# A change to a kernel

A Trainium2 kernel in Tile for eight cores. Each change is traced through the code before it is run; then its result is given, and at the end why.

## The inputs

From the reference program:

~~~python
kernel_name = 'mk_conv_preact_d2_conv_nchw64_r2_425499'
~~~

The reference program's inputs, by name, type and shape, before any split over the cores:

~~~text
x: bfloat16 [16, 32, 128, 128]
L0_conv_att_w1: bfloat16 [17, 32]
L0_conv_bn_gamma: bfloat16 [17]
L0_conv_bn_beta: bfloat16 [17]
L0_conv_att_w2: bfloat16 [4, 17]
L0_conv_weight: bfloat16 [4, 32, 1, 3, 3]
L0_conv_conv1_w: bfloat16 [32, 32]
L0_conv_conv1_b: bfloat16 [32]
L1_conv_w_hidden: bfloat16 [192, 32]
L1_conv_w_dw: bfloat16 [192, 1, 3, 3]
L1_conv_norm_w: bfloat16 [64]
L1_conv_norm_b: bfloat16 [64]
L1_conv_w_out: bfloat16 [32, 64]
~~~

## The kernel

This version passes the check below.

~~~python
import numpy as np
import ml_dtypes
import concourse.bass as bass
import concourse.tile as tile
from concourse import mybir
from concourse.libnrt import (
    PhysicalAddress,
    get_dma_mask_from_physical,
    logical_to_physical_core_id,
)
F32 = mybir.dt.float32
BF16 = mybir.dt.bfloat16
AF = mybir.ActivationFunctionType
ALU = mybir.AluOpType
AX = mybir.AxisListType
GN_EPS = 1e-5
LN_EPS = 1e-5
BN_EPS = 1e-5
def input_shard_spec():
    return {"x": (("core_a", "core_b", "hbm"), None, None, None)}
def _dft_tables():
    py, px = np.meshgrid(np.arange(8), np.arange(8), indexing="ij")
    aq, ak, ci = [], [], []
    done = set()
    for ky in range(8):
        for kx in range(8):
            if (ky, kx) in done:
                continue
            done.add((ky, kx))
            done.add(((-ky) % 8, (-kx) % 8))
            th = 2 * np.pi * (ky * py + kx * px) / 8
            re, im = np.cos(th).ravel(), -np.sin(th).ravel()
            if ky % 4 == 0 and kx % 4 == 0:
                aq.append(re)
                ak.append(re)
                ci.append(re / 64)
                continue
            aq += [re, im, re, im]
            ak += [re, im, im, re]
            ci += [2 * re / 64, -2 * re / 64, 2 * im / 64, 2 * im / 64]
    pad = 128 - len(aq)
    z = [np.zeros(64)] * pad
    return np.array(aq + z), np.array(ak + z), np.array(ci + z)
def _constants():
    aq, ak, ci = _dft_tables()
    fq = np.concatenate([aq.T, aq.T], 0)
    fk = np.concatenate([ak.T, ak.T], 0)
    blk = np.kron(np.eye(2), np.ones((64, 64)))
    cent = np.eye(128) - blk / 64
    ones = np.kron(np.eye(2), np.ones((64, 32))) / 64
    bf = np.concatenate([fq, fk, ci, cent, ones, np.eye(128)], 1)
    sel = np.kron(np.ones((4, 4)), np.eye(32)) / 4
    f32 = np.concatenate([sel, np.eye(128)], 1)
    return bf.astype(ml_dtypes.bfloat16), f32.astype(np.float32)
def kernel(tc, ins, outs):
    nc = tc.nc
    out = outs[0]
    x = ins["x"]
    cbf_np, cf_np = _constants()
    cbf_d = nc.inline_tensor(cbf_np, name="dft_consts")
    cf_d = nc.inline_tensor(cf_np, name="sel_consts")
    import contextlib
    import itertools
    with contextlib.ExitStack() as es:
        E = es.enter_context
        const = E(tc.tile_pool(name="const", bufs=1))
        big = E(tc.tile_pool(name="big", bufs=2))
        mid = E(tc.tile_pool(name="mid", bufs=2))
        work = E(tc.tile_pool(name="work", bufs=3))
        small = E(tc.tile_pool(name="small", bufs=2))
        psum = E(tc.tile_pool(name="ps", bufs=1, space=bass.MemoryType.PSUM))
        dram = E(tc.tile_pool(name="dram", bufs=1, space=bass.MemoryType.DRAM))
        turn = [0]
        def ps(bank=None):
            if bank is None:
                bank = turn[0]
                turn[0] = (bank + 1) % 8
            return psum.tile([128, 512], F32, name=f"ps{bank}", tag=f"ps{bank}")
        gath = dram.tile([16, 32, 128, 128], BF16, name="gath")
        x4 = [mid.tile([128, 4, 10, 128], BF16, name="x4", tag="x4") for _ in range(2)]
        cbf = const.tile([128, cbf_np.shape[1]], BF16, name="cbf")
        cf = const.tile([128, 256], F32, name="cf")
        XS, XR, XW = 32 * 128 * 128, 128, 128
        xa = x[:, :, :, :]
        def load_x4(b):
            t = x4[b]
            def rows(s, g, n, r, k):
                off = xa.offset + b * XS + (s * 32 + g * 8 - 1 + r) * XR
                return bass.AP(xa.tensor, off, [[8 * XR, n], [128 * XR, 32], [1, k * XW]])
            for s in (1, 2):
                nc.sync.dma_start(t[:, s].rearrange("p r w -> p (r w)"), rows(s, 0, 4, 0, 10))
            nc.sync.dma_start(t[32:128, 0].rearrange("p r w -> p (r w)"), rows(0, 1, 3, 0, 10))
            nc.sync.dma_start(t[0:32, 0, 1:10].rearrange("p r w -> p (r w)"), rows(0, 0, 1, 1, 9))
            nc.sync.dma_start(t[0:96, 3].rearrange("p r w -> p (r w)"), rows(3, 0, 3, 0, 10))
            nc.sync.dma_start(t[96:128, 3, 0:9].rearrange("p r w -> p (r w)"), rows(3, 3, 1, 0, 9))
        eps = const.tile([128, 1], F32, name="eps")
        nc.vector.memset(eps[:], GN_EPS)
        for t in x4:
            nc.vector.memset(t[0:32, 0, 0, :], 0.0)
            nc.vector.memset(t[96:128, 3, 9, :], 0.0)
        load_x4(0)
        aw1_b = const.tile([32, 17], BF16, name="aw1_b")
        nc.scalar.dma_start(cf[:], cf_d[:, :])
        nc.scalar.dma_start(aw1_b[:], ins["L0_conv_att_w1"].rearrange("h c -> c h"))
        nc.scalar.preload_act_table_set("natural_log_exp_and_others")
        wk_b = const.tile([32, 37], BF16, name="wk_b")
        c1_b = const.tile([32, 32], BF16, name="c1_b")
        aw2_b = const.tile([17, 6], BF16, name="aw2_b")
        def col(name):
            return ins[name].rearrange("(h a) -> h a", a=1)
        nc.gpsimd.dma_start(c1_b[:], ins["L0_conv_conv1_w"][:, :])
        nc.gpsimd.dma_start(
            wk_b[:, 0:36].rearrange("c (k t) -> c k t", k=4),
            ins["L0_conv_weight"].rearrange("k c a i j -> c k (a i j)"),
        )
        nc.gpsimd.dma_start(wk_b[:, 36:37], col("L0_conv_conv1_b"))
        nc.gpsimd.dma_start(aw2_b[:, 0:4], ins["L0_conv_att_w2"].rearrange("k h -> h k"))
        nc.gpsimd.dma_start(aw2_b[:, 4:5], col("L0_conv_bn_gamma"))
        nc.gpsimd.dma_start(aw2_b[:, 5:6], col("L0_conv_bn_beta"))
        load_x4(1)
        nc.sync.dma_start(cbf[:], cbf_d[:, :])
        wh = const.tile([96, 2, 32], BF16, name="wh")
        wd = const.tile([96, 2, 9], BF16, name="wd")
        wo_b = const.tile([32, 64], BF16, name="wo_b")
        nwb_b = const.tile([64, 2], BF16, name="nwb_b")
        nc.gpsimd.dma_start(wh[:], ins["L1_conv_w_hidden"].rearrange("(h o) c -> o h c", h=2))
        nc.gpsimd.dma_start(
            wd[:], ins["L1_conv_w_dw"].rearrange("(h o) a i j -> o h (a i j)", h=2)
        )
        nc.gpsimd.dma_start(wo_b[:], ins["L1_conv_w_out"][:, :])
        nc.gpsimd.dma_start(nwb_b[:, 0:1], col("L1_conv_norm_w"))
        nc.gpsimd.dma_start(nwb_b[:, 1:2], col("L1_conv_norm_b"))
        fq, fk = cbf[:, 0:128], cbf[:, 128:256]
        ci = cbf[:, 256:320]
        cent = cbf[:, 320:448]
        ones = cbf[:, 448:512]
        identb = cbf[:, 512:640]
        sel, ident = cf[:, 0:128], cf[:, 128:256]
        def f32_of(t, name):
            f = const.tile(list(t.shape), F32, name=name)
            nc.scalar.copy(f[:], t[:])
            return f
        def l0_params():
            c1r = const.tile([32, 4, 32], F32, name="c1r")
            nc.scalar.copy(c1r[:], c1_b[:].unsqueeze(1).to_broadcast([32, 4, 32]))
            p = ps(4)
            nc.tensor.matmul(
                p[:, 0:32], c1r[:].rearrange("o g c -> o (g c)"), ident[0:32, 0:32], start=True, stop=True
            )
            c1T = const.tile([128, 32], F32, name="c1T")
            nc.scalar.copy(c1T[:], p[:, 0:32])
            wkf = f32_of(wk_b, "wkf")
            p = ps(5)
            nc.tensor.matmul(p[:, 0:37], sel[0:32, :], wkf[:], start=True, stop=True)
            wk = const.tile([128, 37], F32, name="wk")
            nc.scalar.activation(wk[:], p[:, 0:37], AF.Copy, scale=4.0)
            aw1 = f32_of(aw1_b, "aw1")
            aw2 = const.tile([17, 6], F32, name="aw2")
            nc.scalar.activation(aw2[:, 0:4], aw2_b[:, 0:4], AF.Copy, scale=1.0 / 30.0)
            nc.scalar.activation(aw2[:, 4:5], aw2_b[:, 4:5], AF.Copy, scale=float(1.0 / np.sqrt(1.0 + BN_EPS)))
            nc.scalar.copy(aw2[:, 5:6], aw2_b[:, 5:6])
            return c1T, wk, aw1, aw2
        def l1_params():
            whs = const.tile([96, 2, 9, 32], BF16, name="whs")
            for h in range(2):
                nc.gpsimd.tensor_tensor(
                    whs[:, h],
                    wh[:, h, :].unsqueeze(1).to_broadcast([96, 9, 32]),
                    wd[:, h, :].unsqueeze(2).to_broadcast([96, 9, 32]),
                    op=ALU.mult,
                )
            w1 = const.tile([96, 3, 192], BF16, name="w1")
            for h in range(2):
                p = ps(4 + h)
                for dy in range(3):
                    nc.tensor.matmul(
                        p[0:96, dy * 96 : dy * 96 + 96],
                        whs[:, h, dy * 3 : dy * 3 + 3, :].rearrange("o j c -> o (j c)"),
                        identb[0:96, 0:96],
                        start=True,
                        stop=True,
                    )
                nc.scalar.copy(
                    w1[:, :, h * 96 : h * 96 + 96],
                    p[0:96, 0:288].rearrange("p (d o) -> p d o", d=3),
                )
            p = ps(6)
            for h in range(2):
                O = slice(h * 64, h * 64 + 64)
                nc.tensor.matmul(p[O, 0:32], wo_b[:], identb[0:32, 0:32], start=True, stop=True,
                                 tile_position=(0, h * 64), skip_group_check=True)
                nc.tensor.matmul(p[O, 32:34], identb[0:64, 0:64], nwb_b[:], start=True, stop=True,
                                 tile_position=(0, h * 64), skip_group_check=True)
            nwr = const.tile([128, 34], F32, name="nwr")
            nc.scalar.copy(nwr[:], p[:, 0:34])
            wn = const.tile([128, 64], BF16, name="wn")
            wb = const.tile([128, 64], BF16, name="wb")
            for i, t in enumerate((wn, wb)):
                nc.gpsimd.memset(t[:], 0.0)
                for h in range(2):
                    P = slice(h * 64, h * 64 + 64)
                    nc.scalar.activation(
                        t[P, h * 32 : h * 32 + 32], nwr[P, 0:32], AF.Copy, scale=nwr[P, 32 + i : 33 + i]
                    )
            return w1, wn, wb
        def gn_scalars(stats, tag, bias=None, bank=None):
            mv = small.tile([128, 2], F32, name="mv", tag=tag + "mv")
            nc.vector.bn_aggr(mv[:], stats[:])
            if bias is not None:
                nc.vector.tensor_tensor(mv[:, 0:1], mv[:, 0:1], bias, op=ALU.add)
            nc.vector.scalar_tensor_tensor(
                mv[:, 1:2], mv[:, 0:1], mv[:, 0:1], mv[:, 1:2], op0=ALU.mult, op1=ALU.add
            )
            p = ps(bank)
            nc.tensor.matmul(p[:, 0:2], sel, mv[:], start=True, stop=True)
            yield
            me = small.tile([128, 2], F32, name="me", tag=tag + "me")
            nc.vector.tensor_copy(me[:], p[:, 0:2])
            var = small.tile([128, 2], F32, name="var", tag=tag + "var")
            nc.vector.scalar_tensor_tensor(
                var[:, 0:1], me[:, 0:1], me[:, 0:1], me[:, 1:2], op0=ALU.mult, op1=ALU.subtract
            )
            r = small.tile([128, 2], F32, name="rn", tag=tag + "rn")
            nc.scalar.activation(var[:, 1:2], var[:, 0:1], AF.Ln, scale=-1.0, bias=eps[:])
            nc.scalar.activation(r[:, 0:1], var[:, 1:2], AF.Exp, scale=-0.5)
            yield
            nc.vector.scalar_tensor_tensor(
                r[:, 1:2], me[:, 0:1], -1.0, r[:, 0:1], op0=ALU.mult, op1=ALU.mult
            )
            return me, r
        def l0_stats(b):
            st = small.tile([128, 8, 6], F32, name="st0", tag="st0")
            def chunk(i):
                s, g = (1, 2, 0, 3)[i // 2], i % 2
                nc.vector.bn_stats(
                    st[:, i, :],
                    x4[b][:, s, 1 + 4 * g : 5 + 4 * g, :].rearrange("p r w -> p (r w)"),
                )
            return st, chunk
        def l0_xn():
            xn = mid.tile([128, 4, 10, 130], BF16, name="xn", tag="xn", bufs=2)
            nc.gpsimd.memset(xn[:, :, :, 0:1], 0.0)
            nc.gpsimd.memset(xn[:, :, :, 129:130], 0.0)
            return xn
        def l0_norm(b, xn, r, s, eng):
            eng.tensor_scalar(
                xn[:, s, :, 1:129], x4[b][:, s], r[:, 0:1], r[:, 1:2], op0=ALU.mult, op1=ALU.add
            )
            if s == 0:
                eng.memset(xn[0:32, 0, 0, :], 0.0)
            elif s == 3:
                eng.memset(xn[96:128, 3, 9, :], 0.0)
        def l0_weights(me, r, bank):
            pooled = small.tile([128, 1], F32, name="pooled", tag="pooled")
            nc.vector.scalar_tensor_tensor(
                pooled[:], me[:, 0:1], r[:, 0:1], r[:, 1:2], op0=ALU.mult, op1=ALU.add
            )
            p = ps(bank)
            nc.tensor.matmul(
                p[0:17, 0:128], aw1[:], pooled[0:32, :].to_broadcast([32, 128]), start=True, stop=True
            )
            ab = small.tile([17, 128], F32, name="att_ab", tag="att_ab")
            nc.scalar.activation(ab[:], p[0:17, 0:128], AF.Relu, scale=aw2[:, 4:5], bias=aw2[:, 5:6])
            sg = small.tile([128, 2], F32, name="sg", tag="sg")
            nc.scalar.activation(sg[:, 0:1], pooled[:], AF.Exp, scale=-1.0)
            yield
            p = ps(bank + 1)
            nc.tensor.matmul(p[:, 0:4], ab[:], aw2[:, 0:4], start=True, stop=True)
            yield
            mx = small.tile([128, 1], F32, name="att_mx", tag="att_mx")
            nc.vector.reduce_max(mx[:], p[:, 0:4], axis=AX.X, negate=True)
            ex = small.tile([128, 4], F32, name="att_ex", tag="att_ex")
            nc.scalar.activation(ex[:], p[:, 0:4], AF.Exp, bias=mx[:], accum_out=sg[:, 1:2])
            yield
            tap = small.tile([128, 9, 4], F32, name="tap", tag="tap")
            nc.vector.tensor_tensor(
                tap[:],
                wk[:, 0:36].rearrange("p (k t) -> p t k", k=4),
                ex[:].unsqueeze(1).to_broadcast([128, 9, 4]),
                op=ALU.mult,
            )
            nc.vector.scalar_tensor_tensor(
                sg[:, 0:1], sg[:, 0:1], 1.0, sg[:, 1:2], op0=ALU.add, op1=ALU.mult
            )
            agg = small.tile([128, 9], F32, name="agg", tag="agg")
            nc.vector.reduce_sum(agg[:], tap[:], axis=AX.X)
            nc.vector.reciprocal(sg[:, 0:1], sg[:, 0:1])
            w0 = small.tile([128, 9, 32], BF16, name="w0", tag="w0")
            nc.vector.scalar_tensor_tensor(
                w0[:],
                c1T[:].unsqueeze(1).to_broadcast([128, 9, 32]),
                sg[:, 0:1],
                agg[:].unsqueeze(2).to_broadcast([128, 9, 32]),
                op0=ALU.mult,
                op1=ALU.mult,
            )
            return w0
        def l0_conv(b, xn, half, pt):
            r0 = half * 4
            for t in (9, 0, 1, 2, 3, 4, 5, 6, 7, 8):
                ky, kx = divmod(t, 3)
                for g in range(4):
                    P = slice(g * 32, g * 32 + 32)
                    for s in range(4):
                        if t == 9:
                            w, src = identb[P, g * 32 : g * 32 + 32], x4[b][P, s, r0 + 1 : r0 + 5, :]
                        else:
                            w, src = w0s[b][P, t, :], xn[P, s, r0 + ky : r0 + ky + 4, kx : kx + 128]
                        nc.tensor.matmul(
                            pt[g][s * 32 : s * 32 + 32, :],
                            w,
                            src,
                            start=(t == 9),
                            stop=(t == 8),
                            tile_position=(g * 32, s * 32),
                        )
                yield
        def l0_out(half, pt, y4, g):
            r0 = g * 8 + half * 4
            nc.scalar.activation(
                y4[:, r0 : r0 + 4, 1:129],
                pt[g][:].rearrange("p (r w) -> p r w", r=4),
                AF.Identity,
                bias=wk[:, 36:37],
            )
        def new_y4():
            y4 = mid.tile([128, 32, 130], BF16, name="y4", tag="y4")
            nc.gpsimd.memset(y4[:, :, 0:1], 0.0)
            nc.gpsimd.memset(y4[:, :, 129:130], 0.0)
            return y4, small.tile([128, 8, 6], F32, name="st1", tag="st1")
        def new_y3():
            y3 = big.tile([96, 16, 130, 8], BF16, name="y3", tag="y3")
            nc.gpsimd.memset(y3[:, :, 0, :], 0.0)
            nc.gpsimd.memset(y3[:, :, 129, :], 0.0)
            return y3
        def l0_yn(y4, r, yn, d, q, n, eng):
            dst = yn[d][:, q * 4 : (q + n) * 4].rearrange("p k r x -> p r k x")
            c0 = d + q * 32
            src = y4[:, :, c0 : c0 + 32 * n].rearrange("p r (k x) -> p r k x", x=8)
            eng.tensor_scalar(dst, src, r[:, 0:1], r[:, 1:2], op0=ALU.mult, op1=ALU.add)
            if d == 0 and q == 0:
                eng.memset(yn[0][:, 0, :, 0:1], 0.0)
            elif d == 2 and q + n == 4:
                eng.memset(yn[2][:, 15, :, 7:8], 0.0)
        def l0_gather(yn, y3, d, q, n, eng):
            K = slice(q * 4, (q + n) * 4)
            for s in range(4):
                eng.dma_start(
                    y3[d * 32 : d * 32 + 32, K, 1 + s * 32 : 33 + s * 32, :],
                    yn[d][s * 32 : s * 32 + 32, K],
                )
        def new_yn():
            return [mid.tile([128, 16, 32, 8], BF16, name="yn", tag=f"yn{d}", bufs=1) for d in range(3)]
        bank = dict(q0=0, q1=1, k0=2, k1=3, inv=4, qk0=5, qk1=0, oc=1, v=6, fin=4, dp=7)
        def next_banks():
            b = dict(bank)
            bank.update(q0=b["qk0"], q1=b["qk1"], inv=b["oc"], qk0=b["v"], qk1=b["qk0"], oc=b["qk1"],
                        v=b["fin"], fin=b["oc"])
        class Step:
            def __init__(self, y3, y4, z, band, cg, half=None):
                self.y3, self.y4, self.z, self.band, self.cg, self.half = y3, y4, z, band, cg, half
                self.qk = work.tile([128, 8, 128], BF16, name="qk", tag="qk", bufs=3)
            def where(self, jj, h):
                if self.half is None:
                    return (2 * jj + h) * 32 + self.band * 8, self.cg * 4
                return (2 * self.half + h) * 32 + self.band * 8, self.cg * 8 + jj * 4
            def conv_qk(self, jj):
                p = ps(bank["qk0" if jj == 0 else "qk1"])
                for k in range(2):
                    for h in range(2):
                        r0, c0 = self.where(jj, h)
                        q = k * 2 + h
                        for dy in range(3):
                            for a in range(2):
                                nc.tensor.matmul(
                                    p[a * 64 : a * 64 + 64, q * 128 : q * 128 + 128],
                                    self.y3[:, c0 + k * 2 + a, r0 + dy : r0 + dy + 8, :].rearrange(
                                        "p r x -> p (r x)"
                                    ),
                                    w1[:, dy, 0:128],
                                    start=(dy == 0),
                                    stop=(dy == 2),
                                    tile_position=(0, a * 64),
                                    skip_group_check=True,
                                )
                nc.scalar.copy(
                    self.qk[:, jj * 4 : jj * 4 + 4, :], p[:].rearrange("p (q c) -> p q c", q=4)
                )
            def conv_v(self):
                p = ps(bank["v"])
                for dy in range(3):
                    for jj in range(2):
                        for h in range(2):
                            r0, c0 = self.where(jj, h)
                            src = self.y3[:, c0 : c0 + 4, r0 + dy : r0 + dy + 8, :]
                            nc.tensor.matmul(
                                p[h * 64 : h * 64 + 64, jj * 256 : jj * 256 + 256],
                                w1[:, dy, 128:192],
                                src.rearrange("p k r x -> p k (r x)"),
                                start=(dy == 0 and jj == 0),
                                stop=(dy == 2),
                                tile_position=(0, h * 64),
                                skip_group_check=True,
                            )
                self.v = work.tile([128, 512], BF16, name="v", tag="v", bufs=5)
                nc.scalar.copy(self.v[:], p[:])
            def dft(self):
                qp = [ps(bank["q0"]), ps(bank["q1"])]
                self.kp = [ps(bank["k0"]), ps(bank["k1"])]
                for i, (pp, f) in enumerate(((qp, fq), (self.kp, fk))):
                    for a in range(2):
                        P = slice(a * 64, a * 64 + 64)
                        nc.tensor.matmul(
                            pp[a][:].rearrange("p (q c) -> p q c", q=8),
                            f[P, :],
                            self.qk[P, :, i * 64 : i * 64 + 64],
                            start=True,
                            stop=True,
                            tile_position=(a * 64, 0),
                        )
                self.qh = work.tile([128, 2, 512], BF16, name="qh", tag="qh", bufs=2)
                for a in range(2):
                    nc.scalar.copy(self.qh[:, a, :], qp[a][:])
                self.prod = work.tile([128, 2, 512], BF16, name="prod", tag="prod", bufs=3)
            def products(self, a):
                nc.vector.tensor_tensor(
                    self.prod[:, a, :], self.kp[a][:], self.qh[:, a, :], op=ALU.mult
                )
            def inverse(self, eng=None):
                p = ps(bank["inv"])
                for jk in range(4):
                    for a in range(2):
                        c0 = jk * 128 + a * 64
                        for h in range(2):
                            h0 = jk * 128 + h * 64
                            nc.tensor.matmul(
                                p[h * 64 : h * 64 + 64, c0 : c0 + 64],
                                self.prod[:, a, h0 : h0 + 64],
                                ci,
                                start=True,
                                stop=True,
                                tile_position=(0, h * 64),
                                skip_group_check=True,
                            )
                self.ob = work.tile([128, 512], BF16, name="ob", tag="ob", bufs=3)
                if eng is None:
                    nc.vector.tensor_copy(self.ob[:], p[:])
                else:
                    eng.copy(self.ob[:], p[:])
            def center_halves(self, banks):
                oc = [ps(b) for b in banks]
                C = [slice(0, 256), slice(256, 512)]
                for i in range(2):
                    for h in range(2):
                        H = slice(h * 64, h * 64 + 64)
                        nc.tensor.matmul(oc[i][H, 0:256], cent[:, H], self.ob[:, C[i]], start=True, stop=True,
                                         tile_position=(0, h * 64), skip_group_check=True)
                for i in range(2):
                    nc.scalar.activation(self.sq[:, C[i]], oc[i][:, 0:256], AF.Square)
                for i in range(2):
                    nc.vector.tensor_tensor(self.g[:, C[i]], oc[i][:, 0:256], self.v[:, C[i]], op=ALU.mult)
            def center(self, split=None):
                self.sq = work.tile([128, 512], BF16, name="sq", tag="sq", bufs=3)
                self.g = work.tile([128, 512], BF16, name="g", tag="g", bufs=3)
                if split:
                    self.center_halves(split)
                    return
                oc = ps(bank["oc"])
                for h in range(2):
                    H = slice(h * 64, h * 64 + 64)
                    nc.tensor.matmul(oc[H], cent[:, H], self.ob[:], start=True, stop=True,
                                     tile_position=(0, h * 64), skip_group_check=True)
                nc.scalar.activation(self.sq[:], oc[:], AF.Square)
                nc.vector.tensor_tensor(self.g[:], oc[:], self.v[:], op=ALU.mult)
            def project(self):
                self.project_sums()
                self.rstd()
            def project_sums(self):
                self.fin = ps(bank["fin"])
                self.dp = ps(bank["dp"])
                for dst, w, src in (
                    (self.dp[:, 0:256], wb[:], self.v),
                    (self.dp[:, 256:512], ones, self.sq),
                    (self.fin[:, 0:256], wn[:], self.g),
                ):
                    for jj in range(2):
                        O = slice(jj * 64, jj * 64 + 64)
                        nc.tensor.matmul(
                            dst[O], w, src[:, jj * 256 : jj * 256 + 256],
                            start=True, stop=True, tile_position=(0, jj * 64), skip_group_check=True,
                        )
            def half_mms(self, dst, *terms):
                O = slice(self.cg * 64, self.cg * 64 + 64)
                for m, (w, src) in enumerate(terms):
                    d = dst[O] if len(src.shape) == 2 else dst[O].rearrange("p (k r x) -> p k r x", k=8, r=8)
                    nc.tensor.matmul(d, w, src, start=m == 0, stop=m == len(terms) - 1,
                                     tile_position=(0, O.start), skip_group_check=True)
            def half_gated(self, dst):
                self.half_mms(dst, (wn[:], self.g[:]))
            def half_squares(self, dst):
                self.half_mms(dst, (ones, self.sq[:]))
            def half_rest(self, dst):
                b0, c0, P = self.band * 8, 1 + self.cg * 64, slice(self.half * 64, self.half * 64 + 64)
                res = self.y4[:, b0 : b0 + 8, c0 : c0 + 64].rearrange("p r (k x) -> p k r x", x=8)
                self.half_mms(dst, (wb[:], self.v[:]), (identb[:, P], res))
            def half_z(self, t, rest):
                i, c0 = self.cg * 64, self.cg * 64
                P = slice(self.half * 64, self.half * 64 + 64)
                nc.vector.tensor_tensor(
                    self.z[P, :, c0 : c0 + 64].rearrange("p r (k x) -> p k r x", x=8),
                    t[i : i + 64].rearrange("p (k r x) -> p k r x", k=8, r=8),
                    rest[i : i + 64].rearrange("p (k r x) -> p k r x", k=8, r=8),
                    op=ALU.add,
                )
            def rstd(self):
                rs = work.tile([128, 256], F32, name="rs", tag="rs", bufs=3)
                nc.scalar.activation(rs[:], self.dp[:, 256:512], AF.Ln, bias=eps[:])
                nc.scalar.activation(rs[:], rs[:], AF.Exp, scale=-0.5)
                self.rs = rs
            def finish(self):
                t = work.tile([128, 256], F32, name="t", tag="t", bufs=3)
                nc.vector.tensor_tensor(t[:], self.fin[:, 0:256], self.rs[:], op=ALU.mult)
                nc.vector.tensor_tensor(t[:], t[:], self.dp[:, 0:256], op=ALU.add)
                b0, c0 = self.band * 8, self.cg * 32
                nc.gpsimd.tensor_tensor(
                    self.z[:, :, c0 : c0 + 32].rearrange("p r (k x) -> p k r x", k=4),
                    t[:].rearrange("p (k r x) -> p k r x", k=4, r=8),
                    self.y4[:, b0 : b0 + 8, 1 + c0 : 33 + c0].rearrange("p r (k x) -> p k r x", k=4),
                    op=ALU.add,
                )
        pieces = [(b, band, slice(0, 4)) for b in range(2) for band in range(4)]
        pieces[-1:] = [(1, 3, slice(0, 2)), (1, 3, slice(2, 4))]
        groups = [(2,), (4, 6), (1, 3), (5, 7)]
        few = [(i, j) for i in range(len(pieces) - 3, len(pieces)) for j in range(len(groups))]
        def rows_of(t, piece):
            return t.rearrange("o (s d r) w -> d s o (r w)", s=4, d=4)[piece[1], piece[2]]
        def send(cc, i, z):
            b, band, strips = piece = pieces[i]
            zf = z[:].rearrange("p r w -> p (r w)")
            for arm in tc.SwitchCoreId([mybir.EngineType.Pool, mybir.EngineType.SP]):
                rank = arm.logical % 8
                node0 = arm.logical - rank
                phys = [
                    logical_to_physical_core_id(node0 + r, arm.node_id_4, trn_type="TRN2")
                    for r in range(8)
                ]
                masks = [0] + [get_dma_mask_from_physical(phys[r], phys[0]) for r in range(1, 8)]
                by_group = (i, 0) in few
                if rank == 0:
                    if i == 0:
                        cc.wait_entry_barrier(synchronizes=[gath[:]])
                    queues = itertools.cycle([nc.sync, nc.gpsimd] if by_group else [nc.sync])
                    for k, dst in zip(range(strips.start, strips.stop), rows_of(out[b], piece)):
                        next(queues).dma_start(dst, zf[k * 32 : k * 32 + 32])
                    for j, ranks in enumerate(groups if by_group else [range(1, 8)]):
                        sem = cc.sems[len(pieces) - 3 + few.index((i, j)) if by_group else i]
                        n = sum(masks[r].bit_count() for r in ranks)
                        cc.wait_inc(sem, n, acquire=[rows_of(gath[2 * r + b], piece) for r in ranks])
                        for r in ranks:
                            next(queues).dma_start(
                                rows_of(out[2 * r + b], piece), rows_of(gath[2 * r + b], piece)
                            )
                else:
                    pa = PhysicalAddress.from_phys(phys[0], node_id=arm.node_id_4)
                    j = [rank in ranks for ranks in groups].index(True)
                    cc.remote_dma(
                        rows_of(gath[2 * rank + b], piece),
                        zf[strips.start * 32 : strips.stop * 32],
                        remote_sem=cc.sems[len(pieces) - 3 + few.index((i, j)) if by_group else i],
                        pid=pa.pnc,
                        routing_id=pa.rid,
                        dma_engine_mask=masks[rank],
                    )
        ET = mybir.EngineType
        with tc.manual_schedule(engines={ET.PE, ET.Activation, ET.DVE, ET.SP}):
            def run(gen, fill=lambda: None):
                try:
                    while True:
                        next(gen)
                        fill()
                except StopIteration as e:
                    return e.value
            def take(gen, n):
                for _ in range(n):
                    next(gen)
            ys = [new_y4(), new_y4()]
            y3s = [new_y3(), new_y3()]
            xns = [l0_xn(), l0_xn()]
            c1T, wk, aw1, aw2 = l0_params()
            st0, chunk0 = l0_stats(0)
            st1, chunk1 = l0_stats(1)
            for i in range(8):
                chunk0(i)
            todo = [lambda i=i: chunk1(i) for i in range(8)]
            def fill():
                if todo:
                    todo.pop(0)()
            w0s = {}
            def l0_half(b, half, bank, order):
                p = [ps(bank + g) for g in range(4)]
                conv = l0_conv(b, xns[b], half, p)
                next(conv)
                yield
                run(conv)
                for g, k in zip(range(4), order):
                    yield
                    l0_out(half, p, ys[b][0], g)
                    nc.vector.bn_stats(ys[b][1][:, half * 4 + k, :], p[k][:])
            gn = gn_scalars(st0, "g0", bank=6)
            next(gn)
            fill()
            next(gn)
            fill()
            me, r = run(gn)
            att = l0_weights(me, r, 4)
            next(att)
            l0_norm(0, xns[0], r, 3, nc.gpsimd)
            l0_norm(0, xns[0], r, 0, nc.vector)
            l0_norm(0, xns[0], r, 2, nc.vector)
            next(att)
            half0 = l0_half(0, 0, 0, (1, 0, 3, 2))
            next(half0)
            l0_norm(0, xns[0], r, 1, nc.vector)
            next(att)
            fill()
            w0s[0] = run(att)
            half1 = l0_half(0, 1, 4, (1, 0, 3, 2))
            next(half0)
            take(half1, 2)
            while todo:
                fill()
            gn = gn_scalars(st1, "g0", bank=0)
            next(gn)
            run(half0)
            next(gn)
            take(half1, 2)
            me, r1 = run(gn)
            att = l0_weights(me, r1, 1)
            for s in range(3):
                l0_norm(1, xns[1], r1, s, nc.gpsimd)
            run(half1)
            next(att)
            gn1 = gn_scalars(ys[0][1], "g1", bias=wk[:, 36:37], bank=3)
            next(gn1)
            l0_norm(1, xns[1], r1, 3, nc.vector)
            next(att)
            next(gn1)
            next(att)
            w1, wn, wb = l1_params()
            _, r = run(gn1)
            y4 = ys[0][0]
            yn = new_yn()
            l0_yn(y4, r, yn, 0, 0, 2, nc.vector)
            l0_gather(yn, y3s[0], 0, 0, 2, nc.sync)
            l0_yn(y4, r, yn, 1, 0, 2, nc.vector)
            l0_gather(yn, y3s[0], 1, 0, 2, nc.gpsimd)
            w0s[1] = run(att)
            half0 = l0_half(1, 0, 4, (1, 0, 3, 2))
            half1 = l0_half(1, 1, 0, (1, 0, 3, 2))
            take(half0, 2)
            take(half1, 2)
            l0_yn(y4, r, yn, 2, 0, 2, nc.vector)
            l0_gather(yn, y3s[0], 2, 0, 2, nc.sync)
            for d in range(3):
                l0_yn(y4, r, yn, d, 2, 2, nc.vector)
                l0_gather(yn, y3s[0], d, 2, 2, nc.gpsimd if d == 1 else nc.sync)
            run(half0)
            run(half1)
            y4, sty = ys[1]
            with tc.collective(
                replica_groups=[list(range(8))], shared_outs=[gath[:]], sems=len(pieces) - 3 + len(few)
            ) as cc:
                plan, zs = [], []
                for i, (b, band, strips) in enumerate(pieces):
                    zs.append(None)
                    if strips.stop - strips.start == 4:
                        plan += [(i, b, band, cg, None, cg == 3) for cg in range(4)]
                    else:
                        plan += [(i, b, band, cg, strips.start // 2, cg == 1) for cg in range(2)]
                steps = {}
                N = len(plan)
                def retire(n):
                    steps.pop(n).finish()
                    i, *_, done = plan[n]
                    if done:
                        send(cc, i, zs[i])
                for n in range(N):
                    i, b, band, cg, half, _ = plan[n]
                    if cg == 0:
                        zs[i] = zs[i - 1] if half == 1 else work.tile([128, 8, 128], BF16, name="z", tag="z", bufs=3)
                    new = steps[n] = Step(y3s[b], ys[b][0], zs[i], band, cg, half)
                    prev, old, last, done = (steps.get(n - k) for k in (1, 2, 3, 4))
                    if prev:
                        prev.dft()
                    if old:
                        old.inverse()
                    if done:
                        retire(n - 4)
                    if prev:
                        prev.products(0)
                        prev.products(1)
                    new.conv_qk(0)
                    new.conv_qk(1)
                    if n == N - 1:
                        break
                    if old:
                        old.center()
                    new.conv_v()
                    if last:
                        last.project()
                    next_banks()
                    if n == 0:
                        gn1 = gn_scalars(sty, "g1", bias=wk[:, 36:37], bank=bank["dp"])
                        next(gn1)
                        yn = new_yn()
                    if n == 1:
                        next(gn1)
                    if n == 2:
                        _, r = run(gn1)
                    if 2 <= n <= 13:
                        q, d = divmod(n - 2, 3)
                        l0_yn(y4, r, yn, d, q, 1, nc.vector)
                        if q % 2 == 1:
                            l0_gather(yn, y3s[1], d, q - 1, 2, nc.sync)
                free = [bank[k] for k in ("inv", "dp", "q1", "k0", "k1", "qk0", "q0")]
                def use(*names):
                    for k in names:
                        bank[k] = free.pop(0)
                    return [bank[k] for k in names]
                def pair_rs(e2):
                    rs = work.tile([128, 512], F32, name="rsh", tag="rsh", bufs=2)
                    nc.scalar.activation(rs[:], e2[:], AF.Ln, bias=eps[:])
                    nc.scalar.activation(rs[:], rs[:], AF.Exp, scale=-0.5)
                    return rs
                def pair_t(a, rs):
                    t = work.tile([128, 512], F32, name="th", tag="th", bufs=2)
                    nc.vector.tensor_tensor(t[:], a[:], rs[:], op=ALU.mult)
                    return t
                s0, s1, s2, s3 = (steps[N - 4 + k] for k in range(4))
                oc1 = use("oc")
                s1.center()
                (ba,), (be,) = use("fin"), use("dp")
                a, e2 = ps(ba), ps(be)
                s0.half_squares(e2)
                s0.half_gated(a)
                qs, ks = use("q0", "q1"), use("k0", "k1")
                s3.dft()
                s1.half_squares(e2)
                rs = pair_rs(e2)
                s3.products(0)
                s3.products(1)
                free += qs[0:1]
                inv2 = use("inv")
                s2.inverse()
                s1.half_gated(a)
                s3.conv_v()
                vb = [bank["v"]]
                rest = ps(oc1[0])
                s0.half_rest(rest)
                s1.half_rest(rest)
                t = pair_t(a, rs)
                s0.half_z(t, rest)
                free += qs[1:2]
                inv3 = use("inv")
                s3.inverse(nc.scalar)
                free += inv2
                oc2 = use("oc")
                s2.center()
                s3.center(ks)
                s1.half_z(t, rest)
                send(cc, len(pieces) - 2, s1.z)
                rest = ps(be)
                s2.half_rest(rest)
                s3.half_rest(rest)
                e2 = ps(inv3[0])
                s2.half_squares(e2)
                s3.half_squares(e2)
                rs = pair_rs(e2)
                a = ps(vb[0])
                s2.half_gated(a)
                s3.half_gated(a)
                t = pair_t(a, rs)
                s2.half_z(t, rest)
                s3.half_z(t, rest)
                send(cc, len(pieces) - 1, s3.z)
~~~

## The check

Each version is built for the chip and then run in the instruction-level simulator with its race detector on. The run must end, and the outputs must be finite and agree with the reference within bounds. A version can fail by a data race, a semaphore race, a deadlock, NaN or inf, wrong values, a read of memory that it has not written, or a refusal by the build. The simulator fills memory that was never written with NaN and refuses most reads of bytes that still belong to an earlier tile. Tile gives a tile its slot at its first write; tiles of one tag take their slots in the order in which the code first writes them, while other ready work may be reordered; a deadlock over slots is found when the kernel is built.

## Change 1, to the kernel above

~~~diff
--- before.py
+++ after.py
@@ -171,7 +171,7 @@
                 )
             w1 = const.tile([96, 3, 192], BF16, name="w1")
             for h in range(2):
-                p = ps(4 + h)
+                p = ps(6 + h)
                 for dy in range(3):
                     nc.tensor.matmul(
                         p[0:96, dy * 96 : dy * 96 + 96],
@@ -184,7 +184,7 @@
                     w1[:, :, h * 96 : h * 96 + 96],
                     p[0:96, 0:288].rearrange("p (d o) -> p d o", d=3),
                 )
-            p = ps(6)
+            p = ps(4)
             for h in range(2):
                 O = slice(h * 64, h * 64 + 64)
                 nc.tensor.matmul(p[O, 0:32], wo_b[:], identb[0:32, 0:32], start=True, stop=True,
@@ -242,13 +242,13 @@
             nc.gpsimd.memset(xn[:, :, :, 0:1], 0.0)
             nc.gpsimd.memset(xn[:, :, :, 129:130], 0.0)
             return xn
-        def l0_norm(b, xn, r, s, eng):
+        def l0_norm(b, xn, r, s, eng, lo=0, hi=10):
             eng.tensor_scalar(
-                xn[:, s, :, 1:129], x4[b][:, s], r[:, 0:1], r[:, 1:2], op0=ALU.mult, op1=ALU.add
-            )
-            if s == 0:
+                xn[:, s, lo:hi, 1:129], x4[b][:, s, lo:hi], r[:, 0:1], r[:, 1:2], op0=ALU.mult, op1=ALU.add
+            )
+            if s == 0 and lo == 0:
                 eng.memset(xn[0:32, 0, 0, :], 0.0)
-            elif s == 3:
+            elif s == 3 and hi == 10:
                 eng.memset(xn[96:128, 3, 9, :], 0.0)
         def l0_weights(me, r, bank):
             pooled = small.tile([128, 1], F32, name="pooled", tag="pooled")
@@ -598,14 +598,12 @@
             w0s = {}
             def l0_half(b, half, bank, order):
                 p = [ps(bank + g) for g in range(4)]
-                conv = l0_conv(b, xns[b], half, p)
-                next(conv)
-                yield
-                run(conv)
+                yield from l0_conv(b, xns[b], half, p)
                 for g, k in zip(range(4), order):
+                    l0_out(half, p, ys[b][0], g)
+                    if b == 0:
+                        nc.vector.bn_stats(ys[b][1][:, half * 4 + k, :], p[k][:])
                     yield
-                    l0_out(half, p, ys[b][0], g)
-                    nc.vector.bn_stats(ys[b][1][:, half * 4 + k, :], p[k][:])
             gn = gn_scalars(st0, "g0", bank=6)
             next(gn)
             fill()
@@ -623,44 +621,48 @@
             l0_norm(0, xns[0], r, 1, nc.vector)
             next(att)
             fill()
+            w1, wn, wb = l1_params()
             w0s[0] = run(att)
-            half1 = l0_half(0, 1, 4, (1, 0, 3, 2))
-            next(half0)
-            take(half1, 2)
             while todo:
                 fill()
-            gn = gn_scalars(st1, "g0", bank=0)
+            take(half0, 8)
+            gn = gn_scalars(st1, "g0", bank=4)
             next(gn)
-            run(half0)
+            take(half0, 1)
             next(gn)
+            half1 = l0_half(0, 1, 4, (1, 0, 3, 2))
+            take(half1, 4)
+            take(half0, 2)
+            me, r1 = run(gn)
+            att = l0_weights(me, r1, 0)
+            take(half0, 2)
+            next(att)
+            take(half1, 5)
+            next(att)
+            take(half1, 1)
+            for s in range(4):
+                l0_norm(1, xns[1], r1, s, nc.gpsimd, 0, 6)
+            for s in range(4):
+                l0_norm(1, xns[1], r1, s, nc.gpsimd, 6, 10)
+            next(att)
             take(half1, 2)
-            me, r1 = run(gn)
-            att = l0_weights(me, r1, 1)
-            for s in range(3):
-                l0_norm(1, xns[1], r1, s, nc.gpsimd)
+            w0s[1] = run(att)
             run(half1)
-            next(att)
-            gn1 = gn_scalars(ys[0][1], "g1", bias=wk[:, 36:37], bank=3)
+            half0 = l0_half(1, 0, 0, (1, 0, 3, 2))
+            take(half0, 2)
+            gn1 = gn_scalars(ys[0][1], "g1", bias=wk[:, 36:37], bank=7)
             next(gn1)
-            l0_norm(1, xns[1], r1, 3, nc.vector)
-            next(att)
+            take(half0, 8)
             next(gn1)
-            next(att)
-            w1, wn, wb = l1_params()
             _, r = run(gn1)
             y4 = ys[0][0]
             yn = new_yn()
-            l0_yn(y4, r, yn, 0, 0, 2, nc.vector)
-            l0_gather(yn, y3s[0], 0, 0, 2, nc.sync)
-            l0_yn(y4, r, yn, 1, 0, 2, nc.vector)
-            l0_gather(yn, y3s[0], 1, 0, 2, nc.gpsimd)
-            w0s[1] = run(att)
-            half0 = l0_half(1, 0, 4, (1, 0, 3, 2))
-            half1 = l0_half(1, 1, 0, (1, 0, 3, 2))
-            take(half0, 2)
-            take(half1, 2)
-            l0_yn(y4, r, yn, 2, 0, 2, nc.vector)
-            l0_gather(yn, y3s[0], 2, 0, 2, nc.sync)
+            for q in range(2):
+                for d in range(3):
+                    l0_yn(y4, r, yn, d, q, 1, nc.vector)
+                    l0_gather(yn, y3s[0], d, q, 1, nc.gpsimd if d == 1 else nc.sync)
+            half1 = l0_half(1, 1, 4, (1, 0, 3, 2))
+            take(half1, 10)
             for d in range(3):
                 l0_yn(y4, r, yn, d, 2, 2, nc.vector)
                 l0_gather(yn, y3s[0], d, 2, 2, nc.gpsimd if d == 1 else nc.sync)
@@ -709,19 +711,22 @@
                     if last:
                         last.project()
                     next_banks()
-                    if n == 0:
-                        gn1 = gn_scalars(sty, "g1", bias=wk[:, 36:37], bank=bank["dp"])
+                    if n < 2:
+                        for k in range(4 * n, 4 * n + 4):
+                            nc.vector.bn_stats(sty[:, k, :], y4[:, 4 * k : 4 * k + 4, 1:129])
+                    if n == 1:
+                        gn1 = gn_scalars(sty, "g1", bank=bank["dp"])
                         next(gn1)
                         yn = new_yn()
-                    if n == 1:
+                    if n == 2:
                         next(gn1)
-                    if n == 2:
+                    if n == 3:
                         _, r = run(gn1)
-                    if 2 <= n <= 13:
-                        q, d = divmod(n - 2, 3)
-                        l0_yn(y4, r, yn, d, q, 1, nc.vector)
-                        if q % 2 == 1:
-                            l0_gather(yn, y3s[1], d, q - 1, 2, nc.sync)
+                    if 4 <= n <= 9:
+                        for q, d in (divmod(2 * n - 8, 3), divmod(2 * n - 7, 3)):
+                            l0_yn(y4, r, yn, d, q, 1, nc.vector)
+                            if q % 2 == 1:
+                                l0_gather(yn, y3s[1], d, q - 1, 2, nc.sync)
                 free = [bank[k] for k in ("inv", "dp", "q1", "k0", "k1", "qk0", "q0")]
                 def use(*names):
                     for k in names:
~~~

### Trace

1. The hunks in diff order.
 - `l1_params` moves from banks 4, 5, 6 to banks 6, 7, 4.
 - `l0_norm` gains a row range `lo:hi`, and its border memsets depend on that range.
 - `l0_half` now yields after each of ten taps and after each of four outputs; `bn_stats` on PSUM runs only for `b == 0`.
 - The layer-0 sequence is reordered. `l1_params` runs before the first half finishes. Image-1 statistics use bank 4, attention 1 uses banks 0 and 1, `gn1` uses bank 7, image-1 half 0 uses banks 0-3 and half 1 uses banks 4-7.
 - The first gathers of image 0 are split per `q`.
 - In the main loop, image 1's `sty` is filled from `y4` at n = 0 and 1, its `gn1` moves to n = 1..3, and `l0_yn` runs two per trip for n = 4..9.

2. Generator counts. `l0_half` gives 10 conv yields plus 4 output yields, 14 in all. The first `half0` takes 1 + 8 + 1 + 2 + 2 = 14, so `next` never raises. The first `half1` takes 4 + 5 + 1 + 2 = 12 and `run(half1)` does the last two. For image 1, `half0` takes 2 + 8 and `half1` takes 10, and each ends under `run`. The suspended first `half0` has no work left after its fourth output, because its only remaining step is the return.

3. Banks in the opening part. PE, ACT, DVE and SP keep written order, so a tile whose first write precedes the last read of the same tag's earlier tile would be a slot deadlock. `l0_params` reads 4 and 5 at once. `gn` for image 0 writes 6, read by `nc.vector.tensor_copy(me[:], p[:, 0:2])` before `run(gn)` returns. Attention 0 writes 4, read by the `Relu` activation, then writes 5, read by `reduce_max` and the `Exp` in the `next(att)` before `l1_params`. `l1_params` then takes 6, 7 and 4: all earlier readers stand above it. Meanwhile `half0` holds 0-3 with only tap 9 done, and `l1_params` touches none of those.

4. Does the early `l1_params` need something not yet produced? It reads `wh`, `wd`, `wo_b`, `nwb_b` and `cbf`, all loaded before the schedule opens. The `whs` product on GpSimd feeds PE; GpSimd's earlier norm of strip 3 needs only `r` and `x4[0]`. Nothing in `whs` waits on a later PE instruction, so the chain runs forward.

5. Banks in the middle. `gn` for `st1` writes 4 after the `nwr` copy read it. `take(half0,1)` finishes tap 8. `next(gn)` copies bank 4 into `me`, and only then does `half1` open 4-7; its prior readers are the `me` copy for 4, the `ex` activation for 5, and the `w1` copies for 6 and 7. All precede it.

6. Attention 1 with bank 0. Outputs of `half0` come as g0 with stats of p[1], g1 with p[0], g2 with p[3], g3 with p[2]. Both `take(half0, 2)` calls stand before the first `next(att)`, so the matmul into `ps(0)` follows both readers of bank 0. The second matmul, into bank 1, follows `l0_out` g=1 and stats k=1. Closed by the second `take(half0, 2)`.

7. Image-1 conv banks. `half0` opens 0-3 after `w0s[1] = run(att)`; bank 0 was read by `ab`, bank 1 by `mx` and `ex`, and 2 and 3 by the earlier half. `gn1` takes 7 after `run(half1)` read p[3]. It is copied to `me` at the second `next(gn1)`, before the new `half1` opens 4-7. No inversion remains.

8. Weights. `w0s[1]` is assigned before tap 0 of image 1; the first tap, 9, uses only `identb` and `x4`. Tag `w0` has two slots, so the weights of image 0 stay intact.

9. Normalised rows. Half 0 reads rows `0 + ky` through `3 + ky`, at most row 5; `lo=0, hi=6` writes 0..5. Half 1 reads rows 4..9, covered by the two ranges together. Row 0 of strip 0 is zeroed when `lo == 0`, and row 9 of strip 3 when `hi == 10`. The default range for image 0 gives both memsets as before. The `x4` borders were zeroed, so nothing unwritten is read. GpSimd touches only SBUF here.

10. Statistics of image 0. Half 0 fills slots 0..3 and half 1 slots 4..7 before `gn1` aggregates. These come from PSUM without the bias, and `bias=wk[:, 36:37]` adds it to the mean.

11. Statistics of image 1. `y4` already carries the bias through `AF.Identity` with `bias=wk[:, 36:37]`, and the new `gn_scalars` call drops `bias`. At n = 0, k = 0..3 reads rows 0..15; at n = 1, k = 4..7 reads rows 16..31. Columns 1:129 exclude the padding, giving 4 × 128 = 512 values per call. The counts are equal. The bf16 rounding of `y4` is small.

12. Is the three-dimensional, stride-130 input of `bn_stats` legal? Elsewhere the operand is flat, `p r w -> p (r w)`; here rows cannot merge. The output is one `sty[:, k, :]` of six numbers. The access pattern is an ordinary partition plus two free dims, both inside the tile. The Trainium skill does not say how `bn_stats` treats two free dims; this stays the open risk, for the build or for the values.

13. Main loop, bank 7. `gn1` writes `bank["dp"]` = 7 at n = 1; `next_banks` never changes `dp`. The copy comes at n = 2. The first `last.project()` is at n = 3, when `steps.get(0)` exists, and writes `dp` after that copy. The final `run(gn1)` at n = 3 uses only SBUF.

14. `l0_yn` trips. n = 4 gives (0,0) and (0,1); n = 6 gives (1,1) and (1,2), each with a gather from q 0; n = 9 gives (3,1) and (3,2). All 12 pairs run. The `d == 2` border memset fires at q = 3. Image 1's first step is n = 16, after all gathers are issued. The `yn` slots with `bufs=1` wait for image 0's gathers, issued long before.

15. Image 0 gathers. q = 0 and 1 go singly, then `(d, 2, 2)`; together K covers 0..15. Memsets fire at d=0, q=0 and at d=2 with q+n=4. `g1` tags have two slots for two images, so `r` of image 0 survives.

16. Weighing. Bank order, counts, row coverage and statistics all close. The riskiest new access is `nc.vector.bn_stats(sty[:, k, :], y4[:, 4 * k : 4 * k + 4, 1:129])`; its bytes are written by the `l0_out` calls in `run(half0)` and `run(half1)`, and its operand shape is plain. The likeliest failure would be a refusal of that shape, but no printed line forces one. The forecast is a pass.

Verdict before the run: it passes the check (chance of passing: 76 in 100).

### Result

The version passed the check.

## Why change 1 passed

A near version deadlocked:

~~~text
concourse.bass_interp.DeadlockException: Deadlock detected!
Tile ps7_1469 (needed by I-1470, InstMatmult from kernel.py::215) is waiting for a slot of tag 'ps7' (without tag= or offset=, a tile's tag is its name) of pool 'ps' (bufs=1); all of that tag's slots are held by ps7_1454.
If the tiles on a line above must be live at the same time, raise bufs= for their tag or give some of them another tag.
Core 0, ins I-1480, InstMatmult from kernel.py::413 deadlocked waiting for instruction I-1470, InstMatmult from kernel.py::215 to start in instruction I-1480
[cut]
~~~

From that version to this one:

~~~diff
--- before.py
+++ after.py
@@ -712,17 +712,17 @@
                         last.project()
                     next_banks()
-                    if n < 4:
-                        for k in (2 * n, 2 * n + 1):
+                    if n < 2:
+                        for k in range(4 * n, 4 * n + 4):
                             nc.vector.bn_stats(sty[:, k, :], y4[:, 4 * k : 4 * k + 4, 1:129])
-                    if n == 3:
+                    if n == 1:
                         gn1 = gn_scalars(sty, "g1", bank=bank["dp"])
                         next(gn1)
                         yn = new_yn()
-                    if n == 4:
+                    if n == 2:
                         next(gn1)
-                    if n == 5:
+                    if n == 3:
                         _, r = run(gn1)
-                    if 6 <= n <= 11:
-                        for q, d in (divmod(2 * n - 12, 3), divmod(2 * n - 11, 3)):
+                    if 4 <= n <= 9:
+                        for q, d in (divmod(2 * n - 8, 3), divmod(2 * n - 7, 3)):
                             l0_yn(y4, r, yn, d, q, 1, nc.vector)
                             if q % 2 == 1:
~~~

The easiest place to break is bank 7, because `bank["dp"]` serves both `gn_scalars` and `project_sums`, and the pool has `bufs=1`. Here `if n == 1:` issues the `gn1` matmul and `if n == 2:` copies it out with `nc.vector.tensor_copy(me[:], p[:, 0:2])`. The first `last.project()` comes at n = 3, because `steps.get(n - 3)` then first finds step 0. So the bank is free when `self.dp = ps(bank["dp"])` is first written.

The near version started `gn1` under `if n == 3:`, just after that `project()`. The message has I-1470 waiting for tag 'ps7', held by ps7_1454, which is step 0's `dp`: the code writes no other tile of that tag between the layer-0 convolutions and this matmul. Its last reader is `finish`, in `retire(0)` at n = 4. On DVE that follows the `ob` copy of `old.inverse()`, whose matmuls stand on PE behind I-1470. PE therefore waits on DVE and DVE on PE. I-1480, a later matmul, waits for I-1470 to start; it is likely from `prev.dft()`.

The deciding rule is from the message and the code: a tile waits for its tag's only slot, and engines under `manual_schedule` keep written order.

The trace in hindsight. The forecast was right. Step 13 decided it: the write at n = 1 and copy at n = 2 both precede the first `project()` at n = 3, and `next_banks` leaves `dp` at 7. Recounted: the first `half0` takes 1 + 8 + 1 + 2 + 2 = 14; the 12 `l0_yn` pairs fill n = 4 to 9; image 1 begins at n = 16. Step 3 states its rule too strongly. A first write placed before the last read of the tag's earlier tile deadlocks only if that read needs the write itself, or work behind the write on the waiting engine. The first kernel passes although `gn = gn_scalars(st1, "g0", bank=0)` and `next(gn)` write bank 0 before `run(half0)` reads its earlier tile. The bank orders that step 3 lists are right. Step 6 names the wrong call at its end: the first `take(half0, 2)` already holds the last readers of banks 0 and 1. The other steps hold. The pass settles step 12's doubt about `bn_stats` on two free dims for the build and the simulator; a chip was not run.

To carry over. When a statistics matmul moves among pipeline trips and shares a one-slot PSUM tag with a stage, check that its copy-out is written before that stage's first write, or that the stage's last reader can run before the matmul, needing no work written after it on the matmul's in-order engine.
